# A change to a kernel

A Trainium2 kernel in Tile for eight cores. Each change is traced through the code before it is run; then its result is given, and at the end why.

## The inputs

From the reference program:

~~~python
kernel_name = 'mk_flamingo_gated_d2_seqx_r4_c39691'
~~~

The reference program's inputs, by name, type and shape, before any split over the cores:

~~~text
x: bfloat16 [2, 512, 1024]
ctx_4096: bfloat16 [2, 1024, 1024]
g_xattn: bfloat16 [2]
g_ffn: bfloat16 [2]
L0_xattn_x1_scale: bfloat16 [1]
L0_xattn_x1_zp: bfloat16 [1]
L0_xattn_x2_scale: bfloat16 [1]
L0_xattn_x2_zp: bfloat16 [1]
L0_ffn_W_org: bfloat16 [1024, 1024]
L0_ffn_lora_down: bfloat16 [8, 1024, 64]
L0_ffn_lora_up: bfloat16 [8, 64, 1024]
L0_ffn_lora_keys: bfloat16 [8, 128]
L0_ffn_Wq: bfloat16 [128, 1024]
L1_xattn_Wq: bfloat16 [1024, 1024]
L1_xattn_Wk: bfloat16 [1024, 256]
L1_xattn_Wv: bfloat16 [1024, 256]
L1_xattn_Wo: bfloat16 [1024, 1024]
L1_ffn_gate_w: bfloat16 [1025, 3]
L1_ffn_gate_b: bfloat16 [3]
L1_ffn_w1: bfloat16 [3, 1024, 1024]
L1_ffn_b1: bfloat16 [3, 1024]
L1_ffn_w2: bfloat16 [3, 1024, 1024]
L1_ffn_b2: bfloat16 [3, 1024]
~~~

## The kernel

This version passes the check below. Parts that the changes do not touch are left out, as marked.

~~~python
import contextlib
import math
import numpy as np
import concourse.bass as bass
import concourse.tile as tile
from concourse import mybir
from concourse.libnrt import PhysicalAddress
from concourse.kernels.custom_comms import subchip_allgather
from concourse.kernels.custom_comms.operand import DstId, remote_transfer
F32 = mybir.dt.float32
BF = mybir.dt.bfloat16
U8 = mybir.dt.uint8
# ... lines 13 to 17 left out
GROUPS = [list(range(8))]
N_ARMS = subchip_allgather.NODE * (1 if subchip_allgather.plan(4, 0) == subchip_allgather.plan(4, 1) else 4)
D = 1024
KT = 8
HD = 32
# ... lines 23 to 34 left out
def kernel(tc, ins, outs):
    nc = tc.nc
    out = outs[0]
    S, V, A, P, T = nc.sync, nc.vector, nc.scalar, nc.gpsimd, nc.tensor
    ident_np = np.eye(128, dtype=np.float32)
    tab = np.zeros((8, 128, 18), np.float32)
    for r in range(8):
        row = (r % 4) * 128 + np.arange(128)
        for R in range(8):
            tab[r, :, R] = float(R // 4 == r // 4)
            tab[r, :, 8 + R] = float(R == 4 * (r // 4))
        tab[r, :, 16] = (row < VL) / (VL * 1024.0)
# ... lines 47 to 54 stand in the diff
        ap_ = es.enter_context(tc.tile_pool(name="attn", bufs=3))
# ... lines 56 to 64 stand in the diff
                if len(flight) >= IN_FLIGHT:
                    tc.add_manual_dep(
                        d.ins, flight[-IN_FLIGHT].ins.name,
                        mybir.DependencyInfo(mybir.DependencyClass.Sync, mybir.DependencyReason.DATA),
# ... lines 69 to 76 stand in the diff
                    for k in range(0, 4, 2):
                        ld(t[:, 4 * n + k:4 * n + k + 2, :], v[:, n, k:k + 2])
            else:
                v = ap.rearrange("(k p) c -> p k c", p=128)
# ... lines 81 to 90 stand in the diff
        wTf = early[:, 7168:8192]
        wT = wTf.rearrange("p (k n) -> p k n", k=KT)
        q2u = early2[:, 0:4096].bitcast(U8).rearrange("p (k n) -> p k n", k=KT)
        wo_raw = early2[:, 4096:5120]
        kvo = early2[:, 5120:6144]
        q1b = early2[:, 6144:7168]
# ... lines 97 to 134 stand in the diff
        gwl = cp.tile([128, 6], BF, name="gwl")
        ld(gwl[:, 0:3], ins["L1_ffn_gate_w"][D:D + 1, :].to_broadcast([128, 3]), gate=False)
        ld(gwl[:, 3:6], ins["L1_ffn_gate_b"][None, :].to_broadcast([128, 3]), gate=False)
        b1r = cp.tile([24, 128], BF, name="b1r")
# ... lines 139 to 182 stand in the diff
            hT = xp.tile([128, KT, 128], BF, name="hT")
            pt = p1.tile([128, KT, 128], BF, name="pt", tag="b1")
            for n in range(2):
                for k in range(4):
                    T.transpose(pt[:, 4 * n + k, :], h[:, n * 512 + k:(n + 1) * 512:4], ident[:])
            if scale is None:
                V.tensor_copy(hT[:, 0:4, :], pt[:, 0:4, :])
                A.copy(hT[:, 4:8, :], pt[:, 4:8, :])
            else:
# ... lines 192 to 202 stand in the diff
        V.tensor_scalar(q1u[:], x_bf[:], qa[:, 0:1], qa[:, 1:2], ALU.mult, ALU.add)
        V.tensor_scalar(q1b[:], q1u[:], sc[:, 5:6], None, ALU.subtract)
        q1T = xp.tile([128, KT, 128], BF, name="hT")
# ... lines 206 to 260 stand in the diff
                T.matmul(ps_kv[:, g * 256:(g + 1) * 256], lhsT=wkv[:, 0, k, g * 128:(g + 1) * 128],
                         rhs=cT[:, k, :], start=k == 0, stop=k == KT - 1)
        for t in range(2):
# ... lines 264 to 270 stand in the diff
            for arm in tc.SwitchCoreId([mybir.EngineType.Pool], n=N_ARMS):
                me = subchip_allgather.plan(4, arm.node_id_4 & 1)[arm.pa.phys]
                cc.remote_dma_fused([
                    remote_transfer(
                        dst_ids=[DstId(rid=PhysicalAddress.from_phys(w.dst).rid, pnc=PhysicalAddress.from_phys(w.dst).pnc)],
                        dma_engine_mask=w.engines, remote_sem=cc.sems[0].sem, src=kvo, dst=kvs[:, me.rank, :])
# ... lines 277 to 315 stand in the diff
                for k in range(4):
                    for e in range(2):
                        T.matmul(pd[64 * e:64 * e + 64, j, :], lhsT=ldn[:, n, 2 * j + e, k, :], rhs=h1T[:, 4 * n + k, :],
                                 start=n + k == 0, stop=n + k == 4)
        pc = p1.tile([128, 64], F32, name="pc", tag="b1")
        T.matmul(pc[:], lhsT=ones_f[0:1, :], rhs=plall[0:1].rearrange("p r f -> p (r f)"), start=True, stop=True)
        lg = sp.tile([128, 8, 8], F32, name="lg")
        V.tensor_tensor(lg[:], pc[:].rearrange("p (r e) -> p e r", e=8), same_b[:, None, :].to_broadcast([128, 8, 8]), ALU.mult)
        ls = sp.tile([128, 8], F32, name="ls")
        V.reduce_sum(ls[:], lg[:], axis=AX.X)
        nmx = sp.tile([128, 1], F32, name="nmx")
        V.tensor_reduce(nmx[:], ls[:], AX.X, ALU.max, negate=True)
        ce = sp.tile([128, 8], F32, name="ce")
        cs = sp.tile([128, 1], F32, name="cs")
        A.activation(ce[:], ls[:], AF.Exp, bias=nmx[:], accum_out=cs[:])
        cr = sp.tile([128, 1], F32, name="cr")
        V.reciprocal(cr[:], cs[:])
        cf = sp.tile([128, 4], F32, name="cf")
        for hh in range(2):
            q = slice(64 * hh, 64 * hh + 64)
# ... lines 336 to 380 stand in the diff
                    ps = p2.tile([128, D], F32, name="psM", tag="b2")
                    for n in range(2):
                        T.matmul(ps[:, n * 512:(n + 1) * 512], lhsT=Q2[u][64 * i:64 * i + 64, j, :],
                                 rhs=K2[u][64 * i:64 * i + 64, n * 512:(n + 1) * 512], start=True, stop=True)
                    V.tensor_reduce(nms[u][:, j, i:i + 1], ps[:], AX.X, ALU.max, negate=True)
            else:
                pool, tag = (p2, "b2") if u == 0 and j % 2 else (pm, "m2")
                ps = pool.tile([128, 2, 512], F32, name="psM", tag=tag)
                for i in range(2):
                    T.matmul(ps[:, i, :], lhsT=Q2[u][64 * i:64 * i + 64, j, :],
                             rhs=K2[u][64 * i:64 * i + 64].rearrange("p (r c) -> p r c", r=4)[:, :, 0:128],
                             start=True, stop=True)
                V.tensor_reduce(nms[u][:, j, :], ps[:], AX.X, ALU.max, negate=True)
        def put_max(u, shift):
            V.tensor_scalar(m4z[u][:, :, 32:128:64], nms[u][:], shift, None, ALU.add)
            pt = p1.tile([128, 4, 128], F32, name="ptm", tag="b1")
            for j in range(4):
                T.matmul(pt[:, j, :], lhsT=m4z[u][:, j, :], rhs=ident[:], start=True, stop=True)
            V.tensor_tensor(Qm[u][:], pt[:], Q2[u][:], ALU.add)
        def attention(full, shift, ps_o):
            OT = xp.tile([128, KT, 128], BF, name="hT")
# ... lines 402 to 445 stand in the diff
        V.tensor_reduce(okr[:, 0:1], sums[:].rearrange("p u x -> p (u x)"), AX.X, ALU.min)
        V.tensor_reduce(okr[:, 1:2], sums[:].rearrange("p u x -> p (u x)"), AX.X, ALU.max)
        okf = sp.tile([128, 2], BF, name="okf")
        V.tensor_scalar(okf[:, 0:1], okr[:, 0:1], SUM_LO, None, ALU.is_ge)
        V.tensor_scalar(okf[:, 1:2], okr[:, 1:2], SUM_HI, None, ALU.is_le)
        pok = p1.tile([1, 2], F32, name="pok", tag="b1")
        T.matmul(pok[:], lhsT=ones_bf[:, 0:1], rhs=okf[:], start=True, stop=True)
        okt = sp.tile([1, 1], F32, name="okt")
        V.reduce_sum(okt[:], pok[:], axis=AX.X)
        oki = sp.tile([1, 1], I32, name="oki")
        V.tensor_copy(oki[:], okt[:])
# ... lines 457 to 498 stand in the diff
        gb = sp.tile([128, 5, 8], F32, name="gb")
        V.tensor_tensor(gb[:, 0:2], gv[:, 0:2], same_b[:, None, :].to_broadcast([128, 2, 8]), ALU.mult)
        V.tensor_tensor(gb[:, 2:5], gv[:, 2:5], first_b[:, None, :].to_broadcast([128, 3, 8]), ALU.mult)
        vts = sp.tile([128, 5], F32, name="vts")
        V.reduce_sum(vts[:], gb[:], axis=AX.X)
        rat = sp.tile([128, 1], F32, name="rat")
        V.tensor_scalar(rat[:], vts[:, 0:1], 1e-8, None, ALU.add)
        V.reciprocal(rat[:], rat[:])
        V.tensor_tensor(rat[:], rat[:], vts[:, 1:2], ALU.mult)
        LG = sp.tile([128, 2, 3], F32, name="LG")
        V.scalar_tensor_tensor(LG[:, 0, :], gwlf[:, 0:3], rat[:], glg[:], ALU.mult, ALU.add)
        V.scalar_tensor_tensor(LG[:, 1, :], gwlf[:, 0:3], rat[:], vts[:, 2:5], ALU.mult, ALU.add)
        nmx2 = sp.tile([128, 1], F32, name="nmx2")
        V.tensor_reduce(nmx2[:], LG[:, 0, :], AX.X, ALU.max, negate=True)
        gs = sp.tile([128, 3], F32, name="gs")
        gsum = sp.tile([128, 1], F32, name="gsum")
        A.activation(gs[:], LG[:, 0, :], AF.Exp, bias=nmx2[:], accum_out=gsum[:])
# ... lines 516 to 530 left out
        V.tensor_tensor(wv[:, 0:1], v1[:], den[:], ALU.mult)
        V.tensor_tensor(wv[:, 1:2], t1[:, 3:4], den[:], ALU.mult)
        gt = sp.tile([128, 3], F32, name="gt")
# ... lines 534 to 536 left out
        rk = sp.tile([128, 3], F32, name="rk")
        V.scalar_tensor_tensor(rk[:, 0:1], gt[:, 0:1], -1.0, gt[:, 1:2], ALU.mult, ALU.subtract)
        V.tensor_scalar(rk[:, 0:1], rk[:, 0:1], 2.0, None, ALU.add)
        V.scalar_tensor_tensor(rk[:, 1:2], gt[:, 0:1], 1.0, gt[:, 2:3], ALU.add, ALU.subtract)
        V.tensor_tensor(rk[:, 2:3], gt[:, 1:2], gt[:, 2:3], ALU.add)
        cgt = sp.tile([128, 2, 3], F32, name="cgt")
        V.tensor_scalar(cgt[:, 0, :], rk[:], 0.0, wv[:, 0:1], ALU.is_equal, ALU.mult)
        V.tensor_scalar(cgt[:, 1, :], rk[:], 1.0, wv[:, 1:2], ALU.is_equal, ALU.mult)
        cg = sp.tile([128, 3], F32, name="cg")
        V.tensor_tensor(cg[:], cgt[:, 0, :], cgt[:, 1, :], ALU.add)
# ... lines 547 to 561 stand in the diff
            s = slice(c * CH, (c + 1) * CH)
            pf = p2.tile([128, CH], F32, name="pf", tag="b2")
            T.matmul(pf[:], lhsT=identf[:], rhs=x3[:, s], start=True, stop=False)
            T.matmul(pf[:], lhsT=cTb[:], rhs=b2[:, s], start=False, stop=False)
            for e in range(3):
                for k in range(KT):
                    T.matmul(pf[:], lhsT=acts[e][:, k, :], rhs=w2[e][:, k, s], start=False, stop=e == 2 and k == KT - 1)
            V.tensor_copy(ofin[:, s], pf[:])
            with tc.collective(replica_groups=GROUPS, shared_outs=[oall[:, :, s]], sems=1, stream="o") as cc:
                inc = cc.remote_dma_broadcast_einops(oall[:, :, s], ofin[:, s], remote_sem=cc.sems[0], repeat="R p f -> S p R f")
                cc.wait_inc(cc.sems[0], inc, acquire=[oall[:, :, s]])
            S.dma_start(out=ov[:, :, s], in_=oall[:, :, s])
~~~

## The check

Each version is built for the chip and then run in the instruction-level simulator with its race detector on. The run must end, and the outputs must be finite and agree with the reference within bounds. A version can fail by a data race, a semaphore race, a deadlock, NaN or inf, wrong values, a read of memory that it has not written, or a refusal by the build. The simulator fills memory that was never written with NaN and refuses most reads of bytes that still belong to an earlier tile. Tile gives a tile its slot at its first write; tiles of one tag take their slots in the order in which the code first writes them, while other ready work may be reordered; a deadlock over slots is found when the kernel is built.

## Change 1, to the kernel above

~~~diff
--- before.py
+++ after.py
@@ -47,8 +47,8 @@
         tab[r, :, 17] = (row >= VL) / ((512 - VL) * 1024.0)
     ident_d = nc.inline_tensor(ident_np, name="ident_np")
     tab_d = nc.inline_tensor(tab.reshape(8 * 128, 18), name="tab_np")
+    ENG = mybir.EngineType
     with contextlib.ExitStack() as es:
-        wp = es.enter_context(tc.tile_pool(name="wp", bufs=8))
         cp = es.enter_context(tc.tile_pool(name="cp", bufs=1))
         xp = es.enter_context(tc.tile_pool(name="xp", bufs=2))
         sp = es.enter_context(tc.tile_pool(name="sp", bufs=2))
@@ -56,9 +56,11 @@
         p2 = es.enter_context(tc.tile_pool(name="p2", bufs=2, space=PSUM))
         pm = es.enter_context(tc.tile_pool(name="pm", bufs=1, space=PSUM))
         p1 = es.enter_context(tc.tile_pool(name="p1", bufs=2, space=PSUM))
-        pidg = nc.gpsimd.partition_id()
-        pidt = nc.tensor.partition_id()
+        es.enter_context(tc.manual_schedule(engines={ENG.PE, ENG.DVE, ENG.Activation, ENG.Pool, ENG.SP}))
         flight = []
+        slots = [cp.tile([128, KT * D], BF, name=f"slot{i}") for i in range(8)]
+        def wide(i):
+            return slots[i][:].rearrange("p (k n) -> p k n", k=KT)
         def ld(dst, src, gate=True):
             d = S.dma_start(out=dst, in_=src)
             if gate:
@@ -69,8 +71,8 @@
                         reason="bounded loads in flight")
                 flight.append(d)
             return d
-        def load_w(name, ap, interleaved):
-            t = wp.tile([128, KT, D], BF, name=name, tag="w")
+        def load_w(slot, ap, interleaved):
+            t = wide(slot)
             if interleaved:
                 v = ap.rearrange("(n p k) c -> p n k c", n=2, k=4)
                 for n in range(2):
@@ -81,10 +83,10 @@
                 for k in range(0, KT, 2):
                     ld(t[:, k:k + 2, :], v[:, k:k + 2])
             return t
-        early = wp.tile([128, 8 * D], BF, name="early", tag="w")
-        craw = wp.tile([128, KT, D], BF, name="craw", tag="w")
-        q2 = wp.tile([128, KT, D], BF, name="q2", tag="w")
-        early2 = wp.tile([128, 8 * D], BF, name="early2", tag="w")
+        early = slots[0]
+        craw = wide(1)
+        q2 = wide(2)
+        early2 = slots[3]
         wkv = early[:, 0:4096].rearrange("p (a k n) -> p a k n", a=2, k=KT)
         cT = early[:, 4096:6144].rearrange("p (k n) -> p k n", k=KT)
         lwq = early[:, 6144:7168]
@@ -97,38 +99,40 @@
         q1u = early2[:, 7168:7680].bitcast(U8)
         sc_bf = cp.tile([128, 8], BF, name="sc_bf")
         x_bf = cp.tile([128, D], BF, name="x_bf")
+        def ld_scale(eng, i, nm):
+            eng.dma_start(out=sc_bf[:, 4 + i:5 + i], in_=ins[nm][None, :].to_broadcast([128, 1]))
         ld(x_bf[:], ins["x"][0])
-        for i, nm in enumerate(("L0_xattn_x1_scale", "L0_xattn_x1_zp", "L0_xattn_x2_scale", "L0_xattn_x2_zp")):
-            (A, P)[i // 2].dma_start(out=sc_bf[:, 4 + i:5 + i], in_=ins[nm][None, :].to_broadcast([128, 1]))
+        ld_scale(A, 2, "L0_xattn_x2_scale")
+        ld_scale(A, 3, "L0_xattn_x2_zp")
+        ld_scale(A, 0, "L0_xattn_x1_scale")
+        ld_scale(S, 1, "L0_xattn_x1_zp")
+        ident = cp.tile([128, 128], BF, name="ident")
+        P.dma_start(out=ident[:], in_=ident_d[:, :])
         cv = ins["ctx_4096"][0].rearrange("(k p) n -> p k n", p=128)
         for k in range(KT):
             ld(craw[:, k, :], cv[:, k])
-        ident = cp.tile([128, 128], BF, name="ident")
-        P.dma_start(out=ident[:], in_=ident_d[:, :])
+            if k == 5:
+                for i, nm in enumerate(("g_xattn", "g_ffn")):
+                    ld(sc_bf[:, 2 * i:2 * i + 2], ins[nm][None, :].to_broadcast([128, 2]), gate=False)
         ld(wo_raw[:], ins["L0_ffn_W_org"][:, :])
         for a, nm in enumerate(("L1_xattn_Wk", "L1_xattn_Wv")):
             for k in range(0, KT, 4):
                 ld(wkv[:, a, k:k + 4], ins[nm].rearrange("(k p) n -> p k n", p=128)[:, k:k + 4])
-        for i, nm in enumerate(("g_xattn", "g_ffn")):
-            ld(sc_bf[:, 2 * i:2 * i + 2], ins[nm][None, :].to_broadcast([128, 2]), gate=False)
-        tabs = cp.tile([128, 18], F32, name="tabs")
-        P.dma_start(out=tabs[:], in_=tab_d[bass.ds(pidg * 128, 128), :])
-        same_b, first_b, vtm = tabs[:, 0:8], tabs[:, 8:16], tabs[:, 16:18]
         lkeys = cp.tile([8, 128], BF, name="lkeys")
         ld(lkeys[:], ins["L0_ffn_lora_keys"][:, :], gate=False)
         ld(lwq[:], ins["L0_ffn_Wq"][:, :])
-        wTall = wp.tile([128, 8, KT * 128], BF, name="wTall", tag="w")
-        lora = wp.tile([128, 2, KT, 512], BF, name="lora", tag="w")
-        ldv = ins["L0_ffn_lora_down"].rearrange("e (n p k) r -> p n e k r", n=2, k=4)
-        lupv = ins["L0_ffn_lora_up"].rearrange("e r n -> (e r) n").rearrange("(j p) n -> p j n", p=128)
-        lup = lora[:, 1].rearrange("p k n -> p (k n)").rearrange("p (j n) -> p j n", j=4)
+        wTall = slots[4][:].rearrange("p (r f) -> p r f", r=8)
+        lora = slots[5][:].rearrange("p (a k n) -> p a k n", a=2, k=KT)
+        ldv = ins["L0_ffn_lora_down"].rearrange("e (n p k) r -> p n e (k r)", n=2, k=4)
         ldn = lora[:, 0].rearrange("p k n -> p (k n)").rearrange("p (n e k r) -> p n e k r", n=2, e=8, k=4)
         for n in range(2):
             for e in range(0, 8, 4):
-                ld(ldn[:, n, e:e + 4].rearrange("p e k r -> p e (k r)"), ldv[:, n, e:e + 4].rearrange("p e k r -> p e (k r)"))
-        for j in range(0, 4, 1):
+                ld(ldn[:, n, e:e + 4].rearrange("p e k r -> p e (k r)"), ldv[:, n, e:e + 4])
+        lupv = ins["L0_ffn_lora_up"].rearrange("e r n -> (e r) n").rearrange("(j p) n -> p j n", p=128)
+        lup = lora[:, 1].rearrange("p k n -> p (k n)").rearrange("p (j n) -> p j n", j=4)
+        for j in range(4):
             ld(lup[:, j], lupv[:, j])
-        wq = load_w("wq", ins["L1_xattn_Wq"], True)
+        wq = load_w(6, ins["L1_xattn_Wq"], True)
         gw_bf = cp.tile([128, KT, 3], BF, name="gw_bf")
         ld(gw_bf[:].rearrange("p (n k) c -> p n (k c)", n=2),
            ins["L1_ffn_gate_w"][0:D, :].rearrange("(n p k) c -> p n (k c)", n=2, k=4), gate=False)
@@ -139,44 +143,62 @@
         ld(b1r[:], ins["L1_ffn_b1"].rearrange("e (k p) -> (e k) p", p=128), gate=False)
         b2 = cp.tile([3, D], BF, name="b2")
         ld(b2[:], ins["L1_ffn_b2"][:, :], gate=False)
+        wqp = wide(7)
+        K2 = [cp.tile([128, D], BF, name=f"K2_{u}") for u in range(4)]
+        V2 = cp.tile([128, KT, 8, HD + 1], BF, name="V2")
+        m4z = [cp.tile([128, 4, 128], BF, name=f"m4z{u}") for u in range(4)]
+        Q2 = [cp.tile([128, 4, 128], BF, name=f"Q2_{u}") for u in range(4)]
+        Qm = [cp.tile([128, 4, 128], BF, name=f"Qm_{u}") for u in range(4)]
+        ones_bf = cp.tile([128, 128], BF, name="ones_bf")
+        ones_f = cp.tile([128, 128], F32, name="ones_f")
         nhalf = cp.tile([128, 1], F32, name="nhalf")
+        pay = cp.tile([8, 2, 8], F32, name="pay")
+        junk = cp.tile([128, D], BF, name="junk")
+        V.memset(m4z[0][:], 0.0)
+        V.memset(ones_bf[:], 1.0)
         V.memset(nhalf[:], -0.5)
-        ones_bf = cp.tile([128, 128], BF, name="ones_bf")
-        V.memset(ones_bf[:], 1.0)
-        ones_f = cp.tile([128, 128], F32, name="ones_f")
+        V.memset(pay[:], 0.0)
         V.memset(ones_f[:], 1.0)
-        pay = cp.tile([8, 2, 8], F32, name="pay")
-        V.memset(pay[:], 0.0)
-        sc = cp.tile([128, 8], F32, name="sc")
-        V.tensor_copy(sc[:, 4:8], sc_bf[:, 4:8])
-        rs = cp.tile([128, 2], F32, name="rs")
-        V.reciprocal(rs[:, 0:2], sc[:, 4:8:2])
+        for u in range(1, 4):
+            V.memset(m4z[u][:], 0.0)
+        for u in range(2):
+            for i in range(2):
+                V.memset(Q2[u][64 * i + 32:64 * i + 64], 0.0)
+        A.activation(junk[:, 0:1], ones_f[:, 0:1], AF.Exp)
+        warm = pm.tile([128, 512], F32, name="warm", tag="m2")
+        for _ in range(14):
+            T.matmul(warm[:], lhsT=ones_bf[:], rhs=m4z[0][:].rearrange("p j q -> p (j q)"), start=True, stop=True)
         identf = cp.tile([128, 128], F32, name="identf")
-        def gemm(ps, hT, w, first=True, last=True):
-            for n in range(2):
-                for k in range(KT):
-                    T.matmul(ps[:, n * 512:(n + 1) * 512], lhsT=hT[:, k, :], rhs=w(k, n),
-                             start=first and k == 0, stop=last and k == KT - 1)
-        def stats(src):
-            st = sp.tile([128, 2, 6], F32, name="st")
-            for i in range(2):
-                V.bn_stats(st[:, i, :], src[:, i * 512:(i + 1) * 512])
+        tabs = cp.tile([128, 18], F32, name="tabs")
+        same_b, first_b, vtm = tabs[:, 0:8], tabs[:, 8:16], tabs[:, 16:18]
+        def bn(src, st, i):
+            V.bn_stats(st[:, i, :], src[:, i * 512:(i + 1) * 512])
+        def stats_end(st):
             mv = sp.tile([128, 2], F32, name="mv")
             V.bn_aggr(mv[:], st[:])
             ve = sp.tile([128, 1], F32, name="ve")
             V.tensor_scalar(ve[:], mv[:, 1:2], 1e-5, None, ALU.add)
             rstd = sp.tile([128, 1], F32, name="rstd")
             P.tensor_tensor(rstd[:], ve[:], nhalf[:], ALU.pow)
+            return mv, rstd
+        def neg_mean(mv, rstd):
             nmr = sp.tile([128, 1], F32, name="nmr")
             V.tensor_scalar(nmr[:], mv[:, 0:1], rstd[:], -1.0, ALU.mult, ALU.mult)
-            return mv, rstd, nmr
-        def layer_norm(ps, name):
+            return nmr
+        def normalise(src, mv, rstd, nmr):
+            h = xp.tile([128, D], BF, name="h")
+            V.tensor_scalar(h[:, 0:512], src[:, 0:512], mv[:, 0:1], rstd[:], ALU.subtract, ALU.mult)
+            A.activation(h[:, 512:D], src[:, 512:D], AF.Identity, scale=rstd[:], bias=nmr[:])
+            return h
+        def layer_norm(ps, mid=None):
             xt = xp.tile([128, D], F32, name="xres")
+            st = sp.tile([128, 2, 6], F32, name="st")
             A.copy(xt[:, 0:512], ps[:, 0:512])
-            mv, rstd, nmr = stats(ps)
-            h = xp.tile([128, D], BF, name="h")
-            V.tensor_scalar(h[:, 0:512], ps[:, 0:512], mv[:, 0:1], rstd[:], ALU.subtract, ALU.mult)
-            A.activation(h[:, 512:D], ps[:, 512:D], AF.Identity, scale=rstd[:], bias=nmr[:])
+            bn(ps, st, 0)
+            bn(ps, st, 1)
+            mv, rstd = stats_end(st)
+            nmr = neg_mean(mv, rstd)
+            h = normalise(ps, mv, rstd, nmr)
             A.copy(xt[:, 512:D], ps[:, 512:D])
             return xt, h, rstd, nmr
         def transpose_h(h, scale=None):
@@ -192,11 +214,30 @@
                 V.tensor_scalar(hT[:, 0:4, :], pt[:, 0:4, :], scale, None, ALU.mult)
                 A.activation(hT[:, 4:8, :], pt[:, 4:8, :], AF.Copy, scale=scale)
             return hT
-        def residual(ps, xt, stop=False):
+        def residual(ps, xt):
             for n in range(2):
                 s = slice(n * 512, (n + 1) * 512)
-                T.matmul(ps[:, s], lhsT=identf[:], rhs=xt[:, s], start=True, stop=stop)
-        _, rstd, nmr = stats(x_bf)
+                T.matmul(ps[:, s], lhsT=identf[:], rhs=xt[:, s], start=True, stop=False)
+        st = sp.tile([128, 2, 6], F32, name="st")
+        bn(x_bf, st, 0)
+        bn(x_bf, st, 1)
+        sc = cp.tile([128, 8], F32, name="sc")
+        rs = cp.tile([128, 2], F32, name="rs")
+        V.tensor_copy(sc[:, 6:8], sc_bf[:, 6:8])
+        V.reciprocal(rs[:, 1:2], sc[:, 6:7])
+        def quant(k, eng):
+            if eng is A:
+                A.activation(q2u[:, k, :], craw[:, k, :], AF.Identity, scale=rs[:, 1:2], bias=sc[:, 7:8])
+            else:
+                P.tensor_scalar(q2u[:, k, :], craw[:, k, :], rs[:, 1:2], sc[:, 7:8], ALU.mult, ALU.add)
+        def center(k):
+            V.tensor_scalar(q2[:, k, :], q2u[:, k, :], sc[:, 7:8], None, ALU.subtract)
+        mv, rstd = stats_end(st)
+        quant(0, A)
+        quant(1, P)
+        V.tensor_copy(sc[:, 4:6], sc_bf[:, 4:6])
+        V.reciprocal(rs[:, 0:1], sc[:, 4:5])
+        nmr = neg_mean(mv, rstd)
         qa = sp.tile([128, 2], F32, name="qa")
         V.tensor_scalar(qa[:, 0:1], rstd[:], rs[:, 0:1], None, ALU.mult)
         V.tensor_scalar(qa[:, 1:2], nmr[:], rs[:, 0:1], sc[:, 5:6], ALU.mult, ALU.add)
@@ -206,55 +247,69 @@
         pt = p1.tile([128, KT, 128], BF, name="pt", tag="b1")
         for k in range(KT):
             T.transpose(pt[:, k, :], q1b[:, k * 128:(k + 1) * 128], ident[:])
+        quant(2, A)
+        quant(3, P)
+        center(0)
         V.tensor_copy(q1T[:, 0:4, :], pt[:, 0:4, :])
         A.copy(q1T[:, 4:8, :], pt[:, 4:8, :])
-        for k in range(KT):
-            if k % 2 == 0:
-                A.activation(q2u[:, k, :], craw[:, k, :], AF.Identity, scale=rs[:, 1:2], bias=sc[:, 7:8])
-            else:
-                P.tensor_scalar(q2u[:, k, :], craw[:, k, :], rs[:, 1:2], sc[:, 7:8], ALU.mult, ALU.add)
-            V.tensor_scalar(q2[:, k, :], q2u[:, k, :], sc[:, 7:8], None, ALU.subtract)
+        center(1)
+        quant(4, A)
+        quant(5, P)
+        center(2)
+        center(3)
+        quant(6, A)
+        quant(7, P)
+        P.dma_start(out=identf[:], in_=ident_d[:, :])
+        pidg = nc.gpsimd.partition_id()
+        P.dma_start(out=tabs[:], in_=tab_d[bass.ds(pidg * 128, 128), :])
+        pidt = nc.tensor.partition_id()
+        kk = (pidt % 4) * 2
+        ps_a = p2.tile([128, D], F32, name="ps_a", tag="b2")
+        def g1(k):
+            for n in range(2):
+                T.matmul(ps_a[:, n * 512:(n + 1) * 512], lhsT=q1T[:, k, :], rhs=q2[:, k, n * 512:(n + 1) * 512],
+                         start=k == 0, stop=k == KT - 1)
+        for k in range(5):
+            g1(k)
+        center(4)
+        pt = p1.tile([128, KT, 128], BF, name="pt", tag="b1")
+        for n in range(2):
+            for k in range(4):
+                T.transpose(pt[:, 4 * n + k, :], wo_raw[:, n * 512 + k:(n + 1) * 512:4], ident[:])
+        A.copy(wT[:], pt[:])
+        center(5)
+        center(6)
+        center(7)
+        g1(5)
+        g1(6)
+        cts = []
+        for t in range(2):
+            pt = p1.tile([128, KT, 128], BF, name="pt", tag="b1")
+            for k in range(KT):
+                T.transpose(pt[:, k, :], craw[:, bass.ds(kk + t, 1), k * 128:(k + 1) * 128].rearrange("p a n -> p (a n)"), ident[:])
+            A.copy(cT[:, :, t * 128:(t + 1) * 128], pt[:])
+            if t == 0:
+                g1(7)
         V.tensor_copy(sc[:, 0:4], sc_bf[:, 0:4])
         tg = cp.tile([128, 4], F32, name="tg")
         A.activation(tg[:], sc[:, 0:4], AF.Tanh)
         c1 = cp.tile([128, 1], F32, name="c1")
         V.tensor_scalar(c1[:], tg[:, 0:1], sc[:, 4:5], sc[:, 6:7], ALU.mult, ALU.mult)
-        V.tensor_copy(identf[:], ident[:])
-        ps_a = p2.tile([128, D], F32, name="ps_a", tag="b2")
-        for k in range(KT):
-            for n in range(2):
-                T.matmul(ps_a[:, n * 512:(n + 1) * 512], lhsT=q1T[:, k, :], rhs=q2[:, k, n * 512:(n + 1) * 512],
-                         start=k == 0, stop=k == KT - 1)
         x1 = xp.tile([128, D], F32, name="xres")
+        st = sp.tile([128, 2, 6], F32, name="st")
         for n in range(2):
             s = slice(n * 512, (n + 1) * 512)
             V.scalar_tensor_tensor(x1[:, s], ps_a[:, s], c1[:], x_bf[:, s], ALU.mult, ALU.add)
-        K2 = [cp.tile([128, D], BF, name=f"K2_{u}") for u in range(4)]
-        V2 = cp.tile([128, KT, 8, HD + 1], BF, name="V2")
-        m4z = [cp.tile([128, 4, 128], BF, name=f"m4z{u}") for u in range(4)]
-        Q2 = [cp.tile([128, 4, 128], BF, name=f"Q2_{u}") for u in range(4)]
-        Qm = [cp.tile([128, 4, 128], BF, name=f"Qm_{u}") for u in range(4)]
-        for u in range(4):
+        bn(x1, st, 0)
+        bn(x1, st, 1)
+        with tc.collective(replica_groups=GROUPS, shared_outs=[wTall], sems=1, stream="w") as cc:
+            inc = cc.remote_dma_broadcast_einops(wTall, wTf, remote_sem=cc.sems[0], repeat="R p f -> S p R f")
+            cc.wait_inc(cc.sems[0], inc, acquire=[wTall])
+        wTv = wTall.rearrange("p r (k o) -> p r k o", k=KT)
+        for u in range(3):
             for i in range(2):
                 P.memset(K2[u][64 * i + 32:64 * i + 64, :], 1.0)
-                P.memset(Q2[u][64 * i + 32:64 * i + 64], 0.0)
-            P.memset(m4z[u][:], 0.0)
-        P.memset(V2[:, :, :, HD:HD + 1], 1.0)
-        pt = p1.tile([128, KT, 128], BF, name="pt", tag="b1")
-        for n in range(2):
-            for k in range(4):
-                T.transpose(pt[:, 4 * n + k, :], wo_raw[:, n * 512 + k:(n + 1) * 512:4], ident[:])
-        A.copy(wT[:], pt[:])
-        with tc.collective(replica_groups=GROUPS, shared_outs=[wTall[:]], sems=1, stream="w") as cc:
-            inc = cc.remote_dma_broadcast_einops(wTall[:], wTf, remote_sem=cc.sems[0], repeat="R p f -> S p R f")
-            cc.wait_inc(cc.sems[0], inc, acquire=[wTall[:]])
-        wTv = wTall[:].rearrange("p r (k o) -> p r k o", k=KT)
-        kk = (pidt % 4) * 2
-        for t in range(2):
-            pt = p1.tile([128, KT, 128], BF, name="pt", tag="b1")
-            for k in range(KT):
-                T.transpose(pt[:, k, :], craw[:, bass.ds(kk + t, 1), k * 128:(k + 1) * 128].rearrange("p a n -> p (a n)"), ident[:])
-            A.copy(cT[:, :, t * 128:(t + 1) * 128], pt[:])
+        mv, rstd = stats_end(st)
         ps_kv = pm.tile([128, 1024], F32, name="ps_kv", tag="m2")
         for g in range(2):
             for k in range(KT):
@@ -264,7 +319,37 @@
             for k in range(KT):
                 T.matmul(ps_kv[:, 512 + t * 256:512 + (t + 1) * 256], lhsT=cT[:, k, t * 128:(t + 1) * 128],
                          rhs=wkv[:, 1, k, :], start=k == 0, stop=k == KT - 1)
+        nmr = neg_mean(mv, rstd)
+        h1 = normalise(x1, mv, rstd, nmr)
+        h1T = transpose_h(h1, tg[:, 2:3])
         A.copy(kvo[:], ps_kv[:])
+        pk = p1.tile([128, 8], BF, name="pk", tag="b1")
+        T.transpose(pk[:], lkeys[:], ident[0:8, 0:8])
+        kT = cp.tile([128, 8], BF, name="kT")
+        V.tensor_copy(kT[:], pk[:])
+        phs = p1.tile([128, KT], F32, name="phs", tag="b1")
+        for n in range(2):
+            for k in range(4):
+                T.matmul(phs[:, 4 * n + k:4 * n + k + 1], lhsT=h1[:, n * 512 + k:(n + 1) * 512:4], rhs=ones_bf[:, 0:1],
+                         start=True, stop=True)
+        hs = sp.tile([128, KT], F32, name="hs")
+        V.tensor_copy(hs[:], phs[:])
+        pg = p1.tile([128, KT, 8], F32, name="pg", tag="b1")
+        for n in range(2):
+            for k in range(4):
+                T.matmul(pg[:, 4 * n + k, :], lhsT=lwq[:, n * 512 + k:(n + 1) * 512:4], rhs=kT[:], start=True, stop=True)
+        Gm = cp.tile([128, KT, 8], F32, name="Gm")
+        V.tensor_scalar(Gm[:], pg[:], 1.0 / (512.0 * math.sqrt(128.0)), None, ALU.mult)
+        ps_b = p2.tile([128, D], F32, name="ps_b", tag="b2")
+        residual(ps_b, x1)
+        pl = p1.tile([1, 8], F32, name="pl", tag="b1")
+        for k in range(KT):
+            T.matmul(pl[:], lhsT=hs[:, k:k + 1], rhs=Gm[:, k, :], start=k == 0, stop=k == KT - 1)
+        V.tensor_copy(pay[0:1, 0, :], pl[:])
+        plall = cp.tile([8, 8, 8], F32, name="plall")
+        with tc.collective(replica_groups=GROUPS, shared_outs=[plall[:]], sems=1, stream="s") as cc:
+            inc = cc.remote_dma_broadcast_einops(plall[:], pay[:, 0, :], remote_sem=cc.sems[0], repeat="R p f -> S p R f")
+            cc.wait_inc(cc.sems[0], inc, acquire=[plall[:]])
         kvs = cp.tile([128, 4, 1024], BF, name="kvs")
         with tc.collective(replica_groups=GROUPS, shared_outs=[kvs[:]], sems=2, stream="kv") as cc:
             passed = cc.remote_sem_update_broadcast(cc.sems[1]).ins
@@ -277,39 +362,16 @@
                     for w in me.writes])
             cc.wait_inc(cc.sems[0], 16, acquire=[kvs[:]])
             cc.wait_inc(cc.sems[1], passed.remote_sem_inc(), acquire=[kvs[:]])
-        pk = p1.tile([128, 8], BF, name="pk", tag="b1")
-        T.transpose(pk[:], lkeys[:], ident[0:8, 0:8])
-        kT = cp.tile([128, 8], BF, name="kT")
-        V.tensor_copy(kT[:], pk[:])
-        pg = p1.tile([128, KT, 8], F32, name="pg", tag="b1")
+        for i in range(2):
+            P.memset(K2[3][64 * i + 32:64 * i + 64, :], 1.0)
+        P.memset(V2[:, :, :, HD:HD + 1], 1.0)
+        for u in range(2, 4):
+            for i in range(2):
+                P.memset(Q2[u][64 * i + 32:64 * i + 64], 0.0)
         for n in range(2):
-            for k in range(4):
-                T.matmul(pg[:, 4 * n + k, :], lhsT=lwq[:, n * 512 + k:(n + 1) * 512:4], rhs=kT[:], start=True, stop=True)
-        Gm = cp.tile([128, KT, 8], F32, name="Gm")
-        V.tensor_scalar(Gm[:], pg[:], 1.0 / (512.0 * math.sqrt(128.0)), None, ALU.mult)
-        mv, rstd, nmr = stats(x1)
-        h1 = xp.tile([128, D], BF, name="h")
-        V.tensor_scalar(h1[:, 0:512], x1[:, 0:512], mv[:, 0:1], rstd[:], ALU.subtract, ALU.mult)
-        A.activation(h1[:, 512:D], x1[:, 512:D], AF.Identity, scale=rstd[:], bias=nmr[:])
-        h1T = transpose_h(h1, tg[:, 2:3])
-        phs = p1.tile([128, KT], F32, name="phs", tag="b1")
-        for n in range(2):
-            for k in range(4):
-                T.matmul(phs[:, 4 * n + k:4 * n + k + 1], lhsT=h1[:, n * 512 + k:(n + 1) * 512:4], rhs=ones_bf[:, 0:1],
-                         start=True, stop=True)
-        hs = sp.tile([128, KT], F32, name="hs")
-        V.tensor_copy(hs[:], phs[:])
-        pl = p1.tile([1, 8], F32, name="pl", tag="b1")
-        for k in range(KT):
-            T.matmul(pl[:], lhsT=hs[:, k:k + 1], rhs=Gm[:, k, :], start=k == 0, stop=k == KT - 1)
-        V.tensor_copy(pay[0:1, 0, :], pl[:])
-        plall = cp.tile([8, 8, 8], F32, name="plall")
-        with tc.collective(replica_groups=GROUPS, shared_outs=[plall[:]], sems=1, stream="s") as cc:
-            inc = cc.remote_dma_broadcast_einops(plall[:], pay[:, 0, :], remote_sem=cc.sems[0], repeat="R p f -> S p R f")
-            cc.wait_inc(cc.sems[0], inc, acquire=[plall[:]])
-        ps_b = p2.tile([128, D], F32, name="ps_b", tag="b2")
-        residual(ps_b, x1)
-        gemm(ps_b, h1T, lambda k, n: wTv[:, 4 * n:4 * n + 4, k, :], first=False, last=False)
+            for k in range(KT):
+                T.matmul(ps_b[:, n * 512:(n + 1) * 512], lhsT=h1T[:, k, :], rhs=wTv[:, 4 * n:4 * n + 4, k, :],
+                         start=False, stop=False)
         pd = p1.tile([128, 4, 128], F32, name="pd", tag="b1")
         for j in range(4):
             for n in range(2):
@@ -336,45 +398,50 @@
             V.tensor_scalar(cf[q, :], ce[q, hh:8:2], cr[q, :], None, ALU.mult)
         hlT = cp.tile([128, 4, 128], BF, name="hlT")
         for j in range(4):
-            V.tensor_scalar(hlT[:, j, :], pd[:, j, :], cf[:, j:j + 1], None, ALU.mult)
+            if j % 2:
+                A.activation(hlT[:, j, :], pd[:, j, :], AF.Copy, scale=cf[:, j:j + 1])
+            else:
+                V.tensor_scalar(hlT[:, j, :], pd[:, j, :], cf[:, j:j + 1], None, ALU.mult)
         for n in range(2):
             for j in range(4):
                 T.matmul(ps_b[:, n * 512:(n + 1) * 512], lhsT=hlT[:, j, :], rhs=lup[:, j, n * 512:(n + 1) * 512],
                          start=False, stop=j == 3)
-        wqp = wp.tile([128, KT, D], BF, name="wqp", tag="w")
-        for k in range(KT):
-            for g in range(2):
-                (V if (k + g) % 2 else P).tensor_copy(
+        wo = load_w(0, ins["L1_xattn_Wo"], False)
+        w1 = [load_w(1 + e, ins["L1_ffn_w1"][e], True) for e in range(3)]
+        w2 = [load_w(4 + e, ins["L1_ffn_w2"][e], False) for e in range(2)]
+        def put_k(u, cpy):
+            g, a = u // 2, u % 2
+            for i in range(2):
+                cpy(K2[u][64 * i:64 * i + HD, :].rearrange("p (r c) -> p r c", r=4),
+                    kvs[64 * i + 32 * a:64 * i + 32 * a + HD, :, g * 256:(g + 1) * 256])
+        def put_v(r4, cpy):
+            cpy(V2[:, 2 * r4:2 * r4 + 2].rearrange("p t v c -> p (t v) c")[:, :, 0:HD],
+                kvs[:, r4, 512:1024].rearrange("p (x d) -> p x d", d=HD))
+        x2, h2, _, _ = layer_norm(ps_b)
+        put_k(0, P.tensor_copy)
+        for r4 in range(4):
+            put_v(r4, P.tensor_copy)
+        for u in range(1, 4):
+            put_k(u, P.tensor_copy)
+        h2T = transpose_h(h2)
+        for g in range(2):
+            for k in range(KT):
+                V.tensor_copy(
                     wqp[:, k, g * 512:(g + 1) * 512].rearrange("p (j l d) -> p j l d", j=4, l=4),
                     wq[:, k, g * 512:(g + 1) * 512].rearrange("p (l j d) -> p j l d", j=4, l=4),
                 )
-        for g in range(2):
-            for a in range(2):
-                for i in range(2):
-                    P.tensor_copy(
-                        K2[2 * g + a][64 * i:64 * i + HD, :].rearrange("p (r c) -> p r c", r=4),
-                        kvs[64 * i + 32 * a:64 * i + 32 * a + HD, :, g * 256:(g + 1) * 256])
-        for r4 in range(4):
-            P.tensor_copy(
-                V2[:, 2 * r4:2 * r4 + 2].rearrange("p t v c -> p (t v) c")[:, :, 0:HD],
-                kvs[:, r4, 512:1024].rearrange("p (x d) -> p x d", d=HD))
-        wo = load_w("wo", ins["L1_xattn_Wo"], False)
-        w1 = [load_w(f"w1_{e}", ins["L1_ffn_w1"][e], True) for e in range(3)]
-        w2 = [load_w(f"w2_{e}", ins["L1_ffn_w2"][e], False) for e in range(3)]
-        x2, h2, _, _ = layer_norm(ps_b, "h2")
-        h2T = transpose_h(h2)
-        for g in range(2):
             pq = p1.tile([128, 4, 128], F32, name="pq", tag="b1")
-            for j in range(4):
-                for k in range(KT):
+            for k in range(KT):
+                for j in range(4):
                     T.matmul(pq[:, j, :], lhsT=wqp[:, k, g * 512 + j * 128:g * 512 + (j + 1) * 128], rhs=h2T[:, k, :],
-                             start=k == 0, stop=k == KT - 1)
+                             start=k + j == 0, stop=k + j == KT + 2)
             for i in range(2):
                 A.activation(Q2[2 * g][64 * i:64 * i + 32], pq[64 * i:64 * i + 32], AF.Copy, scale=HD ** -0.5)
-                V.tensor_scalar(Q2[2 * g + 1][64 * i:64 * i + 32], pq[64 * i + 32:64 * i + 64], HD ** -0.5, None, ALU.mult)
+            for i in range(2):
+                A.activation(Q2[2 * g + 1][64 * i:64 * i + 32], pq[64 * i + 32:64 * i + 64], AF.Copy, scale=HD ** -0.5)
+        w2.append(load_w(6, ins["L1_ffn_w2"][2], False))
         nms = [cp.tile([128, 4, 2], F32, name=f"nm{u}") for u in range(4)]
         sums = cp.tile([128, 4, 8], F32, name="sums")
-        x3s = []
         def row_max(u, j, full):
             if full:
                 for i in range(2):
@@ -402,44 +469,66 @@
             for j in range(4):
                 row_max(0, j, full)
             put_max(0, shift)
-            for u in range(4):
-                g, a = u // 2, u % 2
-                po = p1.tile([128, 8, HD + 1], F32, name="po", tag="b1")
-                pts = [None] * KT
-                def pv(kt):
-                    for i in range(2):
-                        for j in range(4):
-                            T.matmul(po[:, 4 * i + j, :], lhsT=pts[kt][:, i, j * 128:(j + 1) * 128],
-                                     rhs=V2[:, kt, 4 * g + a + 2 * i, :], start=kt + i + j == 0, stop=kt + i + j == KT + 3)
-                for kt in range(KT):
-                    ps = p2.tile([128, 2, 512], F32, name="psS", tag="b2")
-                    for i in range(2):
-                        T.matmul(ps[:, i, :], lhsT=K2[u][64 * i:64 * i + 64, kt * 128:(kt + 1) * 128],
-                                 rhs=Qm[u][64 * i:64 * i + 64].rearrange("p j q -> p (j q)"), start=True, stop=True)
-                    pts[kt] = ap_.tile([128, 2, 512], BF, name="PT")
-                    A.activation(pts[kt][:], ps[:], AF.Exp)
-                    if kt > 0:
-                        pv(kt - 1)
-                    if u < 3 and kt in (0, 1, 3, 5):
-                        row_max(u + 1, (0, 1, 3, 5).index(kt), full)
-                    if u < 3 and kt == 6:
-                        put_max(u + 1, shift)
-                    if u == 3 and kt == 2:
-                        if ps_o is None:
-                            ps_o = pm.tile([128, D], F32, name="ps_o", tag="m2")
-                        residual(ps_o, x2)
-                pv(KT - 1)
-                V.tensor_copy(sums[:, u, :], po[:, :, HD])
+            pts, po, Ous = {}, {}, {}
+            korder = (0, 1, 2, 3, 4, 6, 5, 7)
+            def wo_part(ks):
+                for n in range(2):
+                    for k in ks:
+                        T.matmul(ps_o[:, n * 512:(n + 1) * 512], lhsT=OT[:, k, :], rhs=wo[:, k, n * 512:(n + 1) * 512],
+                                 start=False, stop=k == 7)
+            def scores(u, kt):
+                ps = p2.tile([128, 2, 512], F32, name="psS", tag="b2")
+                for i in range(2):
+                    T.matmul(ps[:, i, :], lhsT=K2[u][64 * i:64 * i + 64, kt * 128:(kt + 1) * 128],
+                             rhs=Qm[u][64 * i:64 * i + 64].rearrange("p j q -> p (j q)"), start=True, stop=True)
+                pts[u, kt] = ap_.tile([128, 2, 512], BF, name="PT")
+                A.activation(pts[u, kt][:], ps[:], AF.Exp)
+            def pv(u, kt):
+                if kt == 0:
+                    po[u] = p1.tile([128, 8, HD + 1], F32, name="po", tag="b1")
+                for i in range(2):
+                    for j in range(4):
+                        T.matmul(po[u][:, 4 * i + j, :], lhsT=pts[u, kt][:, i, j * 128:(j + 1) * 128],
+                                 rhs=V2[:, kt, 4 * (u // 2) + u % 2 + 2 * i, :], start=kt + i + j == 0,
+                                 stop=kt + i + j == KT + 3)
+            def divide(u):
+                V.tensor_copy(sums[:, u, :], po[u][:, :, HD])
                 rc = sp.tile([128, 8], F32, name="rc")
                 V.reciprocal(rc[:], sums[:, u, :])
                 V.tensor_scalar(rc[:], rc[:], tg[:, 1:2], None, ALU.mult)
-                Ou = ap_.tile([128, 8, HD], BF, name="Ou")
-                V.tensor_tensor(Ou[:], po[:, :, 0:HD], rc[:, :, None].to_broadcast([128, 8, HD]), ALU.mult)
+                Ous[u] = ap_.tile([128, 8, HD], BF, name="Ou")
+                V.tensor_tensor(Ous[u][:], po[u][:, :, 0:HD], rc[:, :, None].to_broadcast([128, 8, HD]), ALU.mult)
+            def put_o(u):
                 pto = p1.tile([128, 2, 128], BF, name="pto", tag="b1")
                 for i in range(2):
-                    T.transpose(pto[:, i, :], Ou[:, 4 * i:4 * i + 4, :].rearrange("p j d -> p (j d)"), ident[:])
-                V.tensor_copy(OT[:, 4 * g + a:4 * g + a + 3:2, :], pto[:])
-            gemm(ps_o, OT, lambda k, n: wo[:, k, n * 512:(n + 1) * 512], first=False)
+                    T.transpose(pto[:, i, :], Ous[u][:, 4 * i:4 * i + 4, :].rearrange("p j d -> p (j d)"), ident[:])
+                k0 = 4 * (u // 2) + u % 2
+                V.tensor_copy(OT[:, k0:k0 + 3:2, :], pto[:])
+            seq = [(u, kt) for u in range(4) for kt in range(KT)]
+            for ix, (u, kt) in enumerate(seq):
+                scores(u, kt)
+                if kt == 1 and u > 0:
+                    put_o(u - 1)
+                if ix > 0:
+                    pv(*seq[ix - 1])
+                    if kt == 0:
+                        divide(u - 1)
+                if u < 3 and kt in (1, 2, 4, 5):
+                    row_max(u + 1, (1, 2, 4, 5).index(kt), full)
+                if u < 3 and kt == 7:
+                    put_max(u + 1, shift)
+                if u == 3 and kt == 2:
+                    if ps_o is None:
+                        ps_o = pm.tile([128, D], F32, name="ps_o", tag="m2")
+                    residual(ps_o, x2)
+                if u == 3 and kt == 4:
+                    wo_part(korder[0:3])
+                if u == 3 and kt == 6:
+                    wo_part(korder[3:6])
+            pv(3, KT - 1)
+            divide(3)
+            put_o(3)
+            wo_part(korder[6:8])
             return ps_o
         ps_o = attention(False, -SHIFT, None)
         okr = sp.tile([128, 2], F32, name="okr")
@@ -457,42 +546,42 @@
         n_ok = nc.values_load(oki[:], min_val=0, max_val=256)
         with tc.If(n_ok < 256):
             attention(True, 0.0, ps_o)
-        x3, h3, rstd, nmr = layer_norm(ps_o, "h3")
+        x3, h3, rstd, nmr = layer_norm(ps_o)
         h3T = transpose_h(h3)
+        rsum = sp.tile([128, 1], F32, name="rsum")
+        A.activation(junk[:], x3[:], AF.Abs, scale=rstd[:], bias=nmr[:], accum_out=rsum[:])
         pgl = p1.tile([128, 4], F32, name="pgl", tag="b1")
         for k in range(KT):
             T.matmul(pgl[:, 0:3], lhsT=h3T[:, k, :], rhs=gw_bf[:, k, :], start=k == 0, stop=k == KT - 1)
-        junk = cp.tile([128, D], BF, name="junk")
-        rsum = sp.tile([128, 1], F32, name="rsum")
-        A.activation(junk[:], x3[:], AF.Abs, scale=rstd[:], bias=nmr[:], accum_out=rsum[:])
         gwlf = cp.tile([128, 6], F32, name="gwlf")
         V.tensor_copy(gwlf[:], gwl[:])
         glg = sp.tile([128, 3], F32, name="glg")
         V.tensor_tensor(glg[:], pgl[:, 0:3], gwlf[:, 3:6], ALU.add)
         V.tensor_copy(pay[0:1, 1, 2:5], glg[0:1, :])
-        pst = p1.tile([1, 2], F32, name="pst", tag="b1")
-        T.matmul(pst[:], lhsT=rsum[:], rhs=vtm, start=True, stop=True)
-        V.tensor_copy(pay[0:1, 1, 0:2], pst[:])
-        gall = cp.tile([8, 8, 8], F32, name="gall")
-        with tc.collective(replica_groups=GROUPS, shared_outs=[gall[:]], sems=1, stream="s") as cc:
-            inc = cc.remote_dma_broadcast_einops(gall[:], pay[:, 1, :], remote_sem=cc.sems[0], repeat="R p f -> S p R f")
-            cc.wait_inc(cc.sems[0], inc, acquire=[gall[:]])
         b1f = cp.tile([128, 24], F32, name="b1f")
         pb = p1.tile([128, 24], BF, name="pb", tag="b1")
         T.transpose(pb[:], b1r[:], ident[0:24, 0:24])
         V.tensor_copy(b1f[:], pb[:])
-        acts = []
-        for e, fn in ((0, AF.Tanh), (1, AF.Gelu), (2, AF.Silu)):
-            aT = cp.tile([128, KT, 128], BF, name=f"aT{e}")
-            for fh in range(2):
-                pp = p1.tile([128, 4, 128], F32, name="pp", tag="b1")
-                for f4 in range(4):
-                    f = 4 * fh + f4
-                    for k in range(KT):
-                        T.matmul(pp[:, f4, :], lhsT=w1[e][:, k, f * 128:(f + 1) * 128], rhs=h3T[:, k, :],
-                                 start=k == 0, stop=k == KT - 1)
-                    A.activation(aT[:, f, :], pp[:, f4, :], fn, bias=b1f[:, 8 * e + f:8 * e + f + 1])
-            acts.append(aT)
+        gall = cp.tile([8, 8, 8], F32, name="gall")
+        acts = [cp.tile([128, KT, 128], BF, name=f"aT{e}") for e in range(3)]
+        fns = (AF.Tanh, AF.Gelu, AF.Silu)
+        def up(e, fh):
+            pp = p1.tile([128, 4, 128], F32, name="pp", tag="b1")
+            for f4 in range(4):
+                f = 4 * fh + f4
+                for k in range(KT):
+                    T.matmul(pp[:, f4, :], lhsT=w1[e][:, k, f * 128:(f + 1) * 128], rhs=h3T[:, k, :],
+                             start=k == 0, stop=k == KT - 1)
+                A.activation(acts[e][:, f, :], pp[:, f4, :], fns[e], bias=b1f[:, 8 * e + f:8 * e + f + 1])
+        up(0, 0)
+        pst = pm.tile([1, 2], F32, name="pst", tag="m2")
+        T.matmul(pst[:], lhsT=rsum[:], rhs=vtm, start=True, stop=True)
+        V.tensor_copy(pay[0:1, 1, 0:2], pst[:])
+        with tc.collective(replica_groups=GROUPS, shared_outs=[gall[:]], sems=1, stream="s") as cc:
+            inc = cc.remote_dma_broadcast_einops(gall[:], pay[:, 1, :], remote_sem=cc.sems[0], repeat="R p f -> S p R f")
+            cc.wait_inc(cc.sems[0], inc, acquire=[gall[:]])
+        up(0, 1)
+        up(1, 0)
         pgb = pm.tile([128, 512], F32, name="pgb", tag="m2")
         T.matmul(pgb[:, 0:64], lhsT=ones_f[0:1, :], rhs=gall[0:1].rearrange("p r f -> p (r f)"), start=True, stop=True)
         gv = pgb[:, 0:64].rearrange("p (r f) -> p f r", f=8)
@@ -547,15 +636,23 @@
         dg = cp.tile([128, 3, 128], F32, name="dg")
         for e in range(3):
             V.tensor_scalar(dg[:, e, :], identf[:], cg[:, e:e + 1], None, ALU.mult)
+        up(1, 1)
         crep = pm.tile([128, 3, 128], F32, name="crep", tag="m2")
         T.matmul(crep[:], lhsT=ones_f[:], rhs=dg[:], start=True, stop=True)
         pcT = p1.tile([3, 128], F32, name="pcT", tag="b1")
         T.transpose(pcT[:], cg[:], identf[:])
         cTb = cp.tile([3, 128], BF, name="cTb")
         V.tensor_copy(cTb[:], pcT[:])
-        for e in range(3):
-            V.tensor_tensor(acts[e][:], acts[e][:], crep[:, e, None, :].to_broadcast([128, KT, 128]), ALU.mult)
-        oall = wp.tile([128, 8, D], BF, name="oall", tag="w")
+        def scale_act(e):
+            for fh in range(2):
+                q = slice(4 * fh, 4 * fh + 4)
+                V.tensor_tensor(acts[e][:, q], acts[e][:, q], crep[:, e, None, :].to_broadcast([128, 4, 128]), ALU.mult)
+        scale_act(0)
+        scale_act(1)
+        up(2, 0)
+        up(2, 1)
+        scale_act(2)
+        oall = wide(7)
         ofin = cp.tile([128, D], BF, name="ofin")
         ov = out.rearrange("b (r p) n -> p (b r) n", p=128)
         for c in range(D // CH):
~~~

### Trace

1. The hunks in diff order, without judgement.
 - Head: pool `wp` (8 bufs) goes and `ENG` appears.
 - Pools: `tc.manual_schedule` over five engines; eight `slot{i}` tiles in `cp`, viewed through `wide(i)`.
 - `load_w` takes a slot number; `early`, `craw`, `q2`, `early2` become slots 0 to 3.
 - Loads: scale columns through `ld_scale`, `ident` earlier, `tabs` later; `wTall`, `lora`, `wq` become slots 4, 5, 6; `ldv` is regrouped.
 - Constants: memsets moved to V, a `warm` tile in `pm` tag `m2`, helpers split (`bn`, `stats_end`, `neg_mean`, `normalise`).
 - Quantisation: `quant(k, eng)`, `center(k)` and `g1(k)` interleaved by hand.
 - Projections, router and collectives reordered: stream `w`, then `s`, then `kv`.
 - `hlT` split over V and A; `put_k`, `put_v`; `wqp` copies on V; `pq` flags and loop order changed; the last `w2` load moved.
 - Attention pipelined as `seq`, with `wo_part` over `korder`.
 - Tail: `pst` moves to `pm`; `up` and `scale_act` are interleaved; `oall` becomes `wide(7)`.

2. Slots. The old tag `w` rotated eight buffers in first-write order: `early`, `craw`, `q2`, `early2`, `wTall`, `lora`, `wq`, `wqp`, then `wo`, three `w1`, three `w2`, `oall`. The new numbers are `wo` in 0, `w1` in 1 to 3, `w2` in 4, 5, 6 and `oall` in 7. The placement is the same. Each slot is 8192 x 2 = 16 KiB, 128 KiB in both versions, so space hardly moves. Reuse inside one tile now rests on read/write tracking of that tile; `wo = load_w(0, ...)` comes after the traced reads of `wkv`, `cT`, `lwq` and `wTf`, so it has earlier readers to wait on.

3. Scale columns. Does each land where it is read? `out=sc_bf[:, 4 + i:5 + i]` gives x2_scale in 6, x2_zp in 7, x1_scale in 4, x1_zp in 5. `V.tensor_copy(sc[:, 6:8], sc_bf[:, 6:8])` precedes `V.reciprocal(rs[:, 1:2], sc[:, 6:7])`, and `sc[:, 4:6]` precedes `rs[:, 0:1]` and `qa`. Columns 0 to 3 are loaded when `k == 5` of the craw loop and copied before `tg`. All are written before use.

4. The constants. `warm` multiplies `ones_bf` by `m4z[0]`, both memset above it. `junk[:, 0:1]` reads `ones_f` after its memset. `identf` is now a DMA from `ident_d`, issued before `residual(ps_b, x1)`. These close.

5. The quantisation, line by line. Question: does each `g1(k)` come after the `center(k)` that writes its operand? The writer is `V.tensor_scalar(q2[:, k, :], q2u[:, k, :], ...)`; the reader is `rhs=q2[:, k, n * 512:(n + 1) * 512]`. In code order:
 - `quant(0, A)`, `quant(1, P)`, the q1 transposes, `quant(2, A)`, `quant(3, P)`, `center(0)`;
 - the `q1T` copies, `center(1)`, `quant(4, A)`, `quant(5, P)`, `center(2)`, `center(3)`;
 - `quant(6, A)`, `quant(7, P)`, then `for k in range(5): g1(k)`;
 - only then `center(4)`, later `center(5)`, `center(6)`, `center(7)`, `g1(5)`, `g1(6)`, and `g1(7)` when `t == 0`.
 Trips k = 0 to 3 read rows that V wrote. The last trip, k = 4, reads `q2[:, 4, 0:512]` and `q2[:, 4, 512:1024]`, and `center(4)` is the line after the loop.

6. Could something else have filled those bytes? `q2` is `wide(2)`, and slot 2 is first written by `center(0)`. Loads go to slot 0 (`wkv`, `lwq`), slot 1 (`craw`), slot 3 (`wo_raw`), slot 5 and slot 6; slot 2 next receives `w1[1]`, much later. `quant(4, A)` writes `q2u`, which lies in `early2`, slot 3. So bytes 8192 to 10239 of slot 2 in each partition have no writer before `g1(4)`.

7. Could the schedule save it? Dependencies follow traced order, so `g1(4)` before `center(4)` is a read followed by a write: V waits for PE, never the reverse. The manual schedule keeps PE and V each in its own written order. No run puts `center(4)` first, and there is no race, because the pair is ordered, only the wrong way round. The Trainium skill's TensorE page says a matmul sums the contraction of its operands into PSUM, so the unwritten row enters every output column of `ps_a`. The slot itself was allocated at `center(0)`, so no allocation error precedes the read.

8. Consequence: never-written SBUF holds NaN in this simulator. `ps_a` feeds `x1` through `V.scalar_tensor_tensor(x1[:, s], ps_a[:, s], ...)`, so everything after it would be NaN too. The first event, however, is the read of memory never written.

9. `pq` flags. `start=k + j == 0` is true only at k = 0, j = 0. The PSUM page of the Trainium skill says this clears the bits of the whole bank in the written quadrants, so j = 1 to 3 at k = 0 overwrite and later k add. `stop` falls on 7 + 3 = 10 = KT + 2. Sound.

10. Attention. `put_o(u)` fills `k0` and `k0 + 2`: u = 0 gives 0, 2; u = 1 gives 1, 3; u = 2 gives 4, 6; u = 3 gives 5, 7. At u = 3, kt = 4 `wo_part` uses 0, 1, 2; at kt = 6 it uses 3, 4, 6, with `put_o(2)` at kt = 1; the last call uses 5, 7 after `put_o(3)`. `residual(ps_o, x2)` at kt = 2 supplies the start. Good.

11. Attention slots. Tag `b1` has two: `po[0]` lives with `ptm` at kt = 7; at (1, 0) `divide(0)` is the last reader of `po[0]`; at (1, 1) `pto` is first written before `po[1]`. `PT` has three buffers: tile ix reuses ix - 3, read by `pv` at iteration ix - 2. In the first pass, tag `m2` passes from the last `row_max(3, ...)` during u = 2 to `ps_o` at u = 3. No cycle shows.

12. Tail. `pst`, `pgb` and `crep` take the single `m2` slot in turn, each after the previous one's readers in code order. `up(e, fh)` covers all six pairs, and each `scale_act(e)` follows both halves of `up` for its e. `oall` in slot 7 follows the last reads of `wqp` by `pq`. These close.

13. Weighing: the one fault found is certain on every schedule and lies at the first large matmul: `g1(4)` reads row 4 of `q2` before `center(4)` writes it. NaN in the output would follow as its effect, which makes E the alternative reading; the cause is an unwritten read. The forecast is a failure by reading memory never written.

Verdict before the run: it reads memory that it has not written, or goes out of bounds (chance of passing: 3 in 100).

### Result

The version read memory that it had not written, or went out of bounds.

~~~text
concourse.bass_interp.WorkerFailure: Worker process crashed during simulation: 1 (exit code 1), 2 (exit code 1), 3 (exit code 1), 4 (exit code 1), 5 (exit code 1), 6 (exit code 1), 7 (exit code 1), 8 (exit code 1)
Worker 1 raised RuntimeError: Attempt to read data for sbuf tensor slot2_119 (id: 8) accessed memory that's uninitialized
(The other workers' errors are in this exception's `raised`, and on stderr.)
~~~

## Trying a fix

Step 5 found it. The message's `slot2_119` is `slots[2]`, seen as `q2`; `g1(4)` reads its row 4 before `center(4)` writes it. The 119 and the id 8 are the tool's own labels. The row must be written first, so `center(4)` moves above the loop.

~~~diff
--- before.py
+++ after.py
@@ -270,7 +270,7 @@
                 T.matmul(ps_a[:, n * 512:(n + 1) * 512], lhsT=q1T[:, k, :], rhs=q2[:, k, n * 512:(n + 1) * 512],
                          start=k == 0, stop=k == KT - 1)
+        center(4)
         for k in range(5):
             g1(k)
-        center(4)
         pt = p1.tile([128, KT, 128], BF, name="pt", tag="b1")
         for n in range(2):
~~~

All five rows that the loop reads now have a writer above it, and rows 5, 6 and 7 already had one. `quant(4, A)` stands earlier, so `center(4)` has its input. V issues the same instructions in the same order, and no tile or byte is added, so no new slot cycle arises. The remaining risk is a second fault behind the crash, in the reordered collectives or the attention pipeline; none is seen in the printed code. Chance of passing: 90 in 100.

The patched version passed the check.

The run confirms that row 4 of `q2` was the blocking fault and that the reordered collectives and the attention pipeline pass with it mended; the patched version was not run on a chip. The patch cures the fault, since `g1(4)` now waits for its writer. It gives up nothing of the change: V keeps its order. Shortening the loop to `range(4)` and calling `g1(4)` after `center(4)` would also serve.

## Why change 1 failed

In traced order a read that precedes the first write of its bytes waits for no writer of them: the later write waits for the read. This follows from the code and the failing run. Before the change, one loop over all eight k wrote every row of `q2` ahead of the first matmul into `ps_a`.

A chip would be harmed too (not run): the matmul would multiply leftover SBUF bytes into `ps_a`, and nothing recomputes that product.

The trace in hindsight. Step 5 decided it, by listing each `center(k)` against its `g1(k)`; steps 6 and 7 excluded another writer and a saving schedule.

Step 2 is false: "in first-write order: `early`, `craw`, `q2`, `early2`, `wTall`, `lora`, `wq`, `wqp`" gives the order of the `tile()` calls. In the kernel before the change the first writes run `craw`, `early2` (through `wo_raw`), `early` (through `wkv`), `lora`, `wq`, `q2`, `wTall`, `wqp`, so "The placement is the same" does not follow. The verdict did not rest on it. Step 1's "memsets moved to V" is too broad: all four `m4z` and the `Q2` for u = 0 and 1 moved, while `K2`, `V2` and `Q2` for u = 2 and 3 stay on P.

Step 7's claim about `manual_schedule` is a guess about the builder, and was not needed. The passing of the patched version supports the closings in steps 9 to 12 for the simulator only.

To carry over. When a kernel's producer and consumer loops are split and interleaved by hand, list for each index the write and the read in code order, above all the last trip of a partial loop such as `range(5)`.
